# A change to a kernel

A Trainium2 kernel in Tile for eight cores. Each change is traced through the code before it is run; then its result is given, and at the end why.

## The inputs

From the reference program:

~~~python
kernel_name = 'mk_xattn_seq_d1_seqx_r4_cb2151'
~~~

The reference program's inputs, by name, type and shape, before any split over the cores:

~~~text
x: bfloat16 [128, 128, 256]
ctx_1024: bfloat16 [128, 128, 256]
L0_xattn_ln1_g: bfloat16 [256]
L0_xattn_ln1_b: bfloat16 [256]
L0_xattn_ln2_g: bfloat16 [256]
L0_xattn_ln2_b: bfloat16 [256]
L0_xattn_ln3_g: bfloat16 [256]
L0_xattn_ln3_b: bfloat16 [256]
L0_xattn_a1_wq: bfloat16 [256, 256]
L0_xattn_a1_wk: bfloat16 [256, 256]
L0_xattn_a1_wv: bfloat16 [256, 256]
L0_xattn_a1_wo: bfloat16 [256, 256]
L0_xattn_a1_bo: bfloat16 [256]
L0_xattn_a2_wq: bfloat16 [256, 256]
L0_xattn_a2_wk: bfloat16 [256, 256]
L0_xattn_a2_wv: bfloat16 [256, 256]
L0_xattn_a2_wo: bfloat16 [256, 256]
L0_xattn_a2_bo: bfloat16 [256]
L0_xattn_ff_w1: bfloat16 [256, 2048]
L0_xattn_ff_b1: bfloat16 [2048]
L0_xattn_ff_w2: bfloat16 [1024, 256]
L0_xattn_ff_b2: bfloat16 [256]
L0_xattn_d_q1: bfloat16 [1]
L0_xattn_d_k1: bfloat16 [1]
L0_xattn_d_v1: bfloat16 [1]
L0_xattn_d_w1: bfloat16 [1]
L0_xattn_d_q2: bfloat16 [1]
L0_xattn_d_k2: bfloat16 [1]
L0_xattn_d_v2: bfloat16 [1]
L0_xattn_d_w2: bfloat16 [1]
~~~

## The kernel

This version passes the check below. Parts that the changes do not touch are left out, as marked.

~~~python
from operator import itemgetter
import numpy as np
import concourse.bass as bass
import concourse.tile as tile
from concourse import mybir
from concourse.libnrt import PhysicalAddress, get_dma_mask_from_physical, logical_to_physical_core_id
from concourse.masks import make_identity
DT = mybir.dt
A = mybir.AluOpType
AF = mybir.ActivationFunctionType
F32, BF, F16, I8, I16, I32 = DT.float32, DT.bfloat16, DT.float16, DT.int8, DT.int16, DT.int32
NB = 16
NG = 4
D = 256
FF = 1024
KS = 4096.0
EPS = 1e-5
def input_shard_spec():
    return {}
def general_path(nc, tc, fb, ps, sp, x_all, c_all, out, W, vec, bo, dl, rdl, odv, par, epst, ident):
    out_r = out[:, :, :].rearrange("b p d -> (b p) d")
    def ptile(nm, dt=F32, n=512):
        return ps.tile([128, n], dt, name=nm, bufs=2)
    sc, rdw = [], []
    for a in range(2):
        s_ = fb.tile([128, 1], F32, name=f"fs{a}")
# ... lines 27 to 29 left out
    vz = fb.tile([128, 8, 48], BF, name="vz")
    nc.vector.memset(vz[:], 0.0)
    with tc.For_i(0, 128, 1) as b:
        rows = bass.ds(b * 128, 128)
        xb = fb.tile([128, D], BF, name="xb")
        nc.sync.dma_start(xb[:], x_all[rows, :])
        cb = fb.tile([128, D], BF, name="cb")
        nc.sync.dma_start(cb[:], c_all[rows, :])
        xf = fb.tile([128, D], F32, name="xf")
        nc.vector.tensor_copy(xf[:], xb[:])
        def tr(src, dst, gam=None, bet=None):
            tp = ptile("mm", BF, 1024)
            for k in range(2):
                nc.tensor.transpose(tp[:, k * 128:(k + 1) * 128], src[:, k * 128:(k + 1) * 128], ident[:])
            for k in range(2):
                if gam is None:
                    nc.vector.tensor_copy(dst[:, k, :], tp[:, k * 128:(k + 1) * 128])
                else:
                    nc.vector.tensor_scalar(out=dst[:, k, :], in0=tp[:, k * 128:(k + 1) * 128], scalar1=gam[:, k:k + 1],
                                            scalar2=bet[:, k:k + 1], op0=A.mult, op1=A.add)
        def ln(n, i):
            stt = fb.tile([128, 6], F32, name="fstt")
            nc.vector.bn_stats(out=stt[:], in_=xf[:])
            mv = fb.tile([128, 2], F32, name="fmv")
            nc.vector.bn_aggr(out=mv[:], in_=stt[:])
            lv = fb.tile([128, 1], F32, name="flv")
            nc.scalar.activation(lv[:], mv[:, 1:2], AF.Ln, bias=epst[:])
            rs = fb.tile([128, 1], F32, name="frs")
            nc.scalar.activation(rs[:], lv[:], AF.Exp, scale=-0.5)
            hn = fb.tile([128, D], BF, name="fhn")
            nc.vector.tensor_scalar(out=hn[:], in0=xf[:], scalar1=mv[:, 0:1], scalar2=rs[:], op0=A.subtract, op1=A.mult)
            hT = fb.tile([128, 2, 128], BF, name=f"fhT{n}")
# ... lines 62 to 64 left out
        cT = fb.tile([128, 2, 128], BF, name="fcT")
        tr(cb[:], cT)
        for a in range(2):
            hT = ln(a + 1, a)
            kvT = hT if a == 0 else cT
            def proj(w, src, rd):
                p = ptile("mm")
                for m in range(2):
                    for k in range(2):
                        nc.tensor.matmul(p[:, m * 128:(m + 1) * 128], lhsT=w[:, k, m * 128:(m + 1) * 128], rhs=src[:, k, :],
                                         start=(k == 0), stop=(k == 1))
                q8 = fb.tile([128, 2, 128], I8, name="fq8", bufs=2)
                nc.scalar.activation(q8[:], p[:, 0:256].rearrange("p (m n) -> p m n", m=2), AF.Identity, scale=rd)
                return q8
            q8 = proj(W[f"a{a + 1}_wq"], hT, rdl[:, 4 * a:4 * a + 1])
            qT = fb.tile([128, 2, 128], BF, name="fqT")
# ... lines 81 to 83 left out
            for pr in range(2):
                t = fb.tile([128, 2, 128], BF, name=f"fkT{pr}")
# ... lines 86 to 90 left out
            v8 = fb.tile([128, 256], I8, name="fv8")
# ... lines 92 to 94 left out
            sim = fb.tile([128, 16, 128], F32, name="fsim")
            for gq in range(4):
                S = sp.tile([128, 4, 128], F32, name="s0", offset=0)
# ... lines 98 to 102 left out
            red = fb.tile([128, 16], F32, name="fred", bufs=2)
# ... lines 104 to 106 left out
            sm = fb.tile([128, 16], F32, name="fsm")
            nc.vector.tensor_reduce(out=sm[:], in_=sim[:], axis=mybir.AxisListType.X, op=A.add)
            ri = fb.tile([128, 16], F32, name="fri")
            nc.vector.reciprocal(ri[:], sm[:])
            nc.vector.tensor_tensor(out=sim[:], in0=sim[:], in1=ri[:, :, None].to_broadcast([128, 16, 128]), op=A.mult)
            pi_ = fb.tile([128, 16, 128], I32, name="fpi")
            nc.vector.tensor_scalar(out=pi_[:], in0=sim[:], scalar1=rdl[:, 4 * a + 3:4 * a + 4], scalar2=None, op0=A.mult)
            pq = fb.tile([128, 16, 128], BF, name="fpq")
            nc.vector.tensor_scalar(out=pq[:], in0=pi_[:], scalar1=0.0, scalar2=255.0, op0=A.max, op1=A.min)
            pp = fb.tile([128, 16, 128], BF, name="fpp")
# ... lines 117 to 121 left out
            o = ps.tile([128, 2, 2, 128], F32, name="acc", bufs=2)
# ... lines 123 to 127 left out
            oT = fb.tile([128, 2, 128], BF, name="foT")
# ... lines 129 to 134 left out
        u = fb.tile([128, 8, 128], BF, name="fu")
        for j in range(8):
# ... lines 137 to 141 left out
            ge = fb.tile([128, 128], BF, name="fge")
# ... lines 143 to 148 left out
        yb = fb.tile([128, D], BF, name="fyb")
        nc.vector.tensor_tensor(out=yb[:], in0=p[:, 0:256], in1=xf[:], op=A.add)
        nc.sync.dma_start(out_r[rows, :], yb[:])
LAT = 0.16
class Buf:
    __slots__ = ("tag", "users", "t")
    def __init__(self, tag):
        self.tag, self.users, self.t = tag, [], None
class Op:
    __slots__ = ("name", "alts", "deps", "prio", "alloc", "uses", "lat", "mode", "gate", "end", "eng", "start", "hook", "seq", "ready", "pm")
RANK = itemgetter(1, 2)
def cls(name):
    n = 0
    while n < len(name) and name[n].isalpha():
        n += 1
    return name[:n] + name[name.index("_"):name.index("_") + 3] if name[:2] in ("pj", "pe") else name[:n]
class Plan:
    def __init__(self, bufs):
        self.ops, self.bufs, self.slack = [], bufs, SLACK
        self.prog, self.window, self.stop = 0, WIN, 32
    def op(self, name, alts, deps=(), prio=0.0, alloc=(), uses=(), lat=0.0, mode=None, gate=None, hook=None):
        o = Op()
        o.name, o.alts, o.prio, o.lat, o.mode, o.gate, o.hook = name, alts, prio, lat, mode, gate, hook
        o.deps = [d for d in deps if d is not None]
        o.alloc, o.uses = list(alloc), list(uses)
        o.end = o.eng = o.start = o.ready = None
        o.seq = len(self.ops)
        o.pm = {"qk": "R", "sm": "C", "av": "C"}.get(name[:2], "F")
        o.prio += PRI.get(cls(name), 0.0)
        for b in o.alloc + o.uses:
            b.users.append(o)
        self.ops.append(o)
        return o
    def run(self):
        free, live = {}, {t: [] for t in self.bufs}
        order, mode, pmode = [], "E", "F"
        wait, succ = {}, {}
        for o in self.ops:
            ds = {id(d): d for d in o.deps}
            wait[id(o)] = len(ds)
            for d in ds:
                succ.setdefault(d, []).append(o)
        todo = [o for o in self.ops if not wait[id(o)]]
        while todo:
            cand = {}
            for o in todo:
                if self.prog < self.stop and o.prio > self.prog + self.window:
                    continue
                if o.gate is not None and not o.gate():
                    continue
                t0, ok = 0.0, True
                for b in o.alloc:
                    lv, n = live[b.tag], self.bufs[b.tag]
                    if len(lv) >= n:
                        old = lv[-n]
                        if any(u.end is None for u in old.users):
                            ok = False
                            break
                        t0 = max([t0] + [u.end - u.lat + LAT for u in old.users])
                if not ok:
                    continue
                if o.ready is None:
                    o.ready = [max([0.0] + [d.end + (LAT if d.eng != a[0] else 0.0 if a[0] == "PE" else 0.08) for d in o.deps]) for a in o.alts]
                for t, (eng, dur, fn, *pen) in zip(o.ready, o.alts):
# ... lines 213 to 215 left out
                    if t0 > t:
                        t = t0
                    if eng == "ACT" and o.mode and o.mode != mode:
                        dur += max(0.0, 1.3 - max(0.0, t - free.get(eng, 0.0)))
                    if eng == "PE" and o.pm != pmode:
                        dur += 0.108
                        pen = [MPEN]
                    cand.setdefault(eng, []).append((t + (pen[0] if pen else 0.0), o.prio, o.seq, dur, o, fn, t))
            assert cand, ("stuck", [o.name for o in todo[:40]])
            pick = None
# ... lines 226 to 234 left out
            o.start, o.eng, free[eng] = t, eng, t + dur
            o.end = t + dur + o.lat
            if eng == "ACT" and o.mode:
                mode = o.mode
            if eng == "PE":
                pmode = o.pm
            for b in o.alloc:
                live[b.tag].append(b)
            todo.remove(o)
            for n in succ.get(id(o), ()):
                wait[id(n)] -= 1
                if not wait[id(n)]:
                    todo.append(n)
            if o.hook:
                o.hook()
            order.append((o, fn))
        self.span = max(o.end for o in self.ops)
        return order
def c_act(n, psum=True, ptr=0):
    return ((61 if psum else 112) + n + 112 * ptr) / 1200.0
def c_dve(n, mode=1, psum=False, ptr=0):
    return ((62 if psum else 66) + 58 * ptr + n / mode) / 960.0
def c_pe(cols, tiled=False):
    return cols / 1950.0 + 0.02
def phys_core(arm, d):
    pa = PhysicalAddress.from_phys(logical_to_physical_core_id(arm.logical + d, arm.node_id_4, trn_type="TRN2"), node_id=arm.node_id_4)
    assert pa.rid == arm.pa.rid
    return pa
def kernel(tc, ins, outs):
    nc = tc.nc
    P = "L0_xattn_"
    x_all = ins["x"][:, :, :].rearrange("b p d -> (b p) d")
    c_all = ins["ctx_1024"][:, :, :].rearrange("b p d -> (b p) d")
    out = outs[0]
    out_v = out[:, :, :].rearrange("(r b) p d -> p r b d", r=8)
    from contextlib import ExitStack
    with ExitStack() as st:
        cpool = st.enter_context(tc.tile_pool(name="cst", bufs=1))
        big = st.enter_context(tc.tile_pool(name="big", bufs=1))
        xu = st.enter_context(tc.tile_pool(name="xu", bufs=1))
        ek0 = st.enter_context(tc.tile_pool(name="ek0", bufs=1))
        wk = st.enter_context(tc.tile_pool(name="wk", bufs=2))
        fk = st.enter_context(tc.tile_pool(name="fk", bufs=2))
        at = st.enter_context(ExitStack())
        ak = at.enter_context(tc.tile_pool(name="ak", bufs=2))
        ps = st.enter_context(tc.tile_pool(name="ps", bufs=1, space=bass.MemoryType.PSUM))
        sp = st.enter_context(tc.tile_pool(name="sp", bufs=1, space=bass.MemoryType.PSUM))
        dr = st.enter_context(tc.tile_pool(name="dr", bufs=4, space=bass.MemoryType.DRAM))
        e0 = st.enter_context(ExitStack())
        BUFS = {"s00": 1, "s01": 1, "s10": 1, "s11": 1, "mm": 2, "acc": 2, "hn": 2, "hT": 4, "qT": 2, "kT0": 2, "kT1": 2, "cT": 2, "c_sb": 2,
                "q8": 4, "v8": 3, "e": 5, "rb": 4, "ti": 2, "pp": 3, "oT": 2, "u": 2, "ge": 3, "yo": 4, "ls": 2, "r": 2,
                "vp": 3}
        BUFS.update(zip(("e", "rb", "ti", "pp"), EB))
        pl = Plan(BUFS)
        op = pl.op
        ACT, DVE, POOL, PE, SP, NIL = "ACT", "DVE", "POOL", "PE", "SP", "NIL"
        W, vec = {}, {}
        pid = nc.sync.partition_id()
        xr = big.tile([128, NB, D], F32, name="xr")
        vps = [big.tile([128, 4, 8, 48], BF, name=f"vp{i}") for i in range(BUFS["vp"])]
        nvp = [0]
        dl_b = cpool.tile([128, 8], BF, name="dl_b")
        dl = cpool.tile([128, 8], F32, name="dl")
        rdl = cpool.tile([128, 8], F32, name="rdl")
        ident = cpool.tile([128, 128], BF, name="ident")
        par = cpool.tile([128, 2], F32, name="par")
        kmask = [cpool.tile([128, 2], F32, name=f"km{a}") for a in range(2)]
        odv = [cpool.tile([128, 1], F32, name=f"od{a}") for a in range(2)]
        mhalf = cpool.tile([128, 4], F32, name="mhalf")
        epst = cpool.tile([128, 1], F32, name="epst")
        zero = cpool.tile([128, 1], F32, name="zero")
        oneh = cpool.tile([128, 8, 32], BF, name="oneh")
        row0 = cpool.tile([128, 128], BF, name="row0")
        gi = cpool.tile([1, 1], I32, name="gi")
        gs = cpool.tile([1, 1], F32, name="gs")
        def load_delta(eng, i):
            nm = ("d_q1", "d_k1", "d_v1", "d_w1", "d_q2", "d_k2", "d_v2", "d_w2")[i]
            eng.dma_start(dl_b[:, i:i + 1], ins[P + nm][:].rearrange("(o k) -> o k", o=1).partition_broadcast(128))
        def conv_delta(a, lo, hi):
            nc.vector.tensor_copy(dl[:, lo:hi], dl_b[:, lo:hi])
            nc.vector.reciprocal(rdl[:, lo:hi], dl[:, lo:hi])
        def masks(a):
            cc = cpool.tile([128, 1], F32, name=f"cc{a}")
            nc.vector.tensor_tensor(out=cc[:], in0=dl[:, 4 * a:4 * a + 1], in1=dl[:, 4 * a + 1:4 * a + 2], op=A.mult)
            nc.vector.tensor_scalar(out=kmask[a][:], in0=par[:], scalar1=cc[:], scalar2=0.25 * KS, op0=A.mult, op1=A.mult)
        def mk_odv(a):
            nc.vector.tensor_tensor(out=odv[a][:], in0=dl[:, 4 * a + 2:4 * a + 3], in1=dl[:, 4 * a + 3:4 * a + 4], op=A.mult)
        def mk_guard():
            gv = cpool.tile([1, 4], F32, name="gv")
            for a in range(2):
                nc.vector.tensor_tensor(out=gv[:, a:a + 1], in0=dl[0:1, 4 * a:4 * a + 1], in1=dl[0:1, 4 * a + 1:4 * a + 2], op=A.mult)
                nc.vector.tensor_copy(gv[:, 2 + a:3 + a], dl[0:1, 4 * a + 3:4 * a + 4])
            gf = cpool.tile([1, 8], F32, name="gf")
            for k, (lo, lim, o_) in enumerate(((0, 36.0 / 65536.0, A.is_lt), (0, 1e-7, A.is_gt), (2, 1e-4, A.is_gt), (2, 1e3, A.is_lt))):
                nc.vector.tensor_scalar(out=gf[:, 2 * k:2 * k + 2], in0=gv[:, lo:lo + 2], scalar1=lim, scalar2=None, op0=o_)
            nc.vector.tensor_reduce(out=gs[:], in_=gf[:], axis=mybir.AxisListType.X, op=A.add)
        def setup_dve():
            nc.vector.memset(epst[:], EPS)
            nc.vector.memset(zero[:], 0.0)
            nc.vector.memset(mhalf[:], -0.5)
            for v in vps:
                nc.vector.memset(v[:, :, :, 16:32], 0.0)
        def setup_pool():
            make_identity(nc, ident[:])
            nc.gpsimd.memset(row0[:], 0.0)
            nc.gpsimd.memset(row0[0:1, :], 1.0)
            nc.gpsimd.memset(oneh[:], 0.0)
            for hh in range(8):
                nc.gpsimd.memset(oneh[:, hh, hh:hh + 1], 1.0)
            nc.gpsimd.memset(oneh[:, 0, 8:32], 1.0)
        pi = cpool.tile([128, 1], I32, name="pi")
        def setup_par():
            pa = cpool.tile([128, 1], I32, name="pa")
            nc.vector.tensor_scalar(out=pa[:], in0=pi[:], scalar1=16, scalar2=None, op0=A.bitwise_and)
            nc.vector.tensor_scalar(out=par[:, 1:2], in0=pa[:], scalar1=1.0 / 16, scalar2=None, op0=A.mult)
            nc.vector.tensor_scalar(out=par[:, 0:1], in0=par[:, 1:2], scalar1=-1.0, scalar2=1.0, op0=A.mult, op1=A.add)
        def load_vec(eng, nm, k):
            t = cpool.tile([128, k], BF, name="vb_" + nm)
            eng.dma_start(t[:], ins[P + nm][:].rearrange("(k p) -> p k", p=128))
            vec[nm] = (t, cpool.tile([128, k], F32, name="vf_" + nm))
        def cvt_vec(nm):
            t, f = vec[nm]
            nc.gpsimd.tensor_copy(f[:], t[:])
            vec[nm] = f
        def load_w(nm, k, n):
            t = W[nm] = cpool.tile([128, k, n], BF, name="w_" + nm)
            nc.sync.dma_start(t[:], ins[P + nm][:, :].rearrange("(k p) n -> p k n", p=128))
        bo = [cpool.tile([128, D], BF, name=f"bc{i}") for i in range(3)]
        def load_bc(i):
            nc.sync.dma_start(bo[i][:], ins[P + ("a1_bo", "a2_bo", "ff_b2")[i]][:].rearrange("(o k) -> o k", o=1).partition_broadcast(128))
        def dma(nm, fn, prio, kb, deps=(), alloc=(), uses=()):
            o = op(nm, [(SP, 0.45, fn)], deps, prio, lat=1.2, alloc=alloc, uses=uses)
            return op(nm + "_t", [("DQ", kb / 330.0, lambda: None)], [o], prio, lat=0.7, uses=tuple(alloc) + tuple(uses))
        pool_ = lambda nm, fn, dur, prio, deps=(), **k: op(nm, [(POOL, dur, fn)], deps, prio, **k)
        dve_ = lambda nm, fn, dur, prio, deps=(), **k: op(nm, [(DVE, dur, fn)], deps, prio, **k)
# ... lines 370 to 373 left out
        def load_x(g, ts):
            if g not in x_g:
                x_g[g] = xu.tile([128, 4, D], BF, name=f"x{g}", offset=2048 * g)
            n = len(ts)
            nc.sync.dma_start(x_g[g][:, ts[0]:ts[0] + n, :],
                              x_all[bass.ds(pid * 2048 + g * 512 + ts[0] * 128, n * 128), :].rearrange("(t p) d -> p t d", p=128))
# ... lines 380 to 385 left out
        def wload(nm, k, n, prio):
            w_op[nm] = dma(nm, lambda: load_w(nm, k, n), prio, k * n * 2 * 128 / 1024.0)
# ... lines 388 to 415 left out
        W["ff_w1"] = cpool.tile([128, 2, 2 * FF], BF, name="w_ff_w1")
        W["ff_w2"] = cpool.tile([128, 8, D], BF, name="w_ff_w2")
# ... lines 418 to 422 left out
        def tile_of(pool, L, key, buf, shape, dt):
            L[key] = pool.tile(shape, dt, name=buf, bufs=BUFS[buf])
        def layer_norm(i, g, prio, src_of, src_ops, parts=((0, 1, 2, 3),)):
            L = {}
# ... lines 427 to 433 left out
            for pi_, ts in enumerate(parts):
                n = len(ts)
                K = {}
                def stats(ts, K=K, n=n, first=True):
                    if first:
                        K["mv"] = wk.tile([128, n, 2], F32, name=f"mv{n}", bufs=6)
                    for t in ts:
                        stt = wk.tile([128, 6], F32, name="stt", bufs=4)
                        nc.vector.bn_stats(out=stt[:], in_=src_of(t))
                        nc.vector.bn_aggr(out=K["mv"][:, t - K["t0"], :], in_=stt[:])
# ... lines 444 to 449 left out
                def rstd_pool(K=K, n=n):
                    ve = wk.tile([128, n], F32, name="ve", bufs=4)
                    nc.gpsimd.tensor_scalar(out=ve[:], in0=K["mv"][:, :, 1], scalar1=EPS, scalar2=None, op0=A.add)
                    rs = K["rs"] = wk.tile([128, n], F32, name="rsp", bufs=6)
                    nc.gpsimd.tensor_tensor(out=rs[:], in0=ve[:], in1=mhalf[:, 0:n], op=A.pow)
                    nb = wk.tile([128, n], F32, name="nb", bufs=4)
                    nc.gpsimd.tensor_tensor(out=nb[:], in0=K["mv"][:, :, 0], in1=rs[:], op=A.mult)
                    K["nn"] = wk.tile([128, n], F32, name="nn", bufs=6)
                    nc.gpsimd.tensor_scalar(out=K["nn"][:], in0=nb[:], scalar1=-1.0, scalar2=None, op0=A.mult)
                def rstd_act(K=K, n=n):
                    lv = wk.tile([128, n], F32, name="lv", bufs=2)
                    nc.scalar.activation(lv[:], K["mv"][:, :, 1], AF.Ln, bias=epst[:])
                    K["rs"] = wk.tile([128, n], F32, name="rs", bufs=2)
                    nc.scalar.activation(K["rs"][:], lv[:], AF.Exp, scale=-0.5)
# ... lines 464 to 469 left out
                    def ap_pool(t=t, K=K):
                        k = t - K["t0"]
                        nc.gpsimd.tensor_scalar(out=L["hn"][:, t, :], in0=src_of(t), scalar1=K["rs"][:, k:k + 1],
                                                scalar2=K["nn"][:, k:k + 1], op0=A.mult, op1=A.add)
                    def ap_dve(t=t, K=K, fast=fast):
                        k = t - K["t0"]
                        if fast:
                            nc.vector.tensor_scalar(out=L["hn"][:, t, :], in0=src_of(t), scalar1=K["mv"][:, k, 0:1],
                                                    scalar2=K["rs"][:, k:k + 1], op0=A.subtract, op1=A.mult)
                        else:
                            nc.vector.tensor_scalar(out=L["hn"][:, t, :], in0=src_of(t), scalar1=K["rs"][:, k:k + 1],
                                                    scalar2=K["nn"][:, k:k + 1], op0=A.mult, op1=A.add)
# ... lines 482 to 488 left out
                T = {}
                def tr(ts=ts, T=T, n=n):
                    T["tp"] = ps.tile([128, 2, n * 128], BF, name="mm", bufs=BUFS["mm"])
                    for k in range(2):
                        for t in ts:
                            nc.tensor.transpose(T["tp"][:, k, (t - ts[0]) * 128:(t - ts[0] + 1) * 128], L["hn"][:, t, k * 128:(k + 1) * 128], ident[:])
                to = op(f"tr{i}{g}{pi_}", [(PE, c_pe(n * 256), tr)], [applied[t] for t in ts] + [o_id], prio + 0.5, alloc=[btp], uses=[bhn])
                evs = []
                for k in range(2):
                    def ev(eng, k=k, ts=ts, T=T, n=n):
                        gam, bet = vec[f"ln{i + 1}_g"][:, k:k + 1], vec[f"ln{i + 1}_b"][:, k:k + 1]
                        dst = L["hT"][:, k, ts[0] * 128:(ts[0] + n) * 128]
                        if eng == ACT:
                            nc.scalar.activation(dst, T["tp"][:, k, :], AF.Identity, scale=gam, bias=bet)
                        else:
                            nc.vector.tensor_scalar(out=dst, in0=T["tp"][:, k, :], scalar1=gam, scalar2=bet, op0=A.mult, op1=A.add)
# ... lines 505 to 511 left out
                def ab(eng, t=t):
                    eng.tensor_tensor(out=xr[:, 4 * g + t, :], in0=src_of(t), in1=bo[i][:], op=A.add)
# ... lines 514 to 516 left out
        def proj(a, g, wn, L, key, bsrc, deps_of, m, prio, part, di):
            n, c0 = len(part) * 128, part[0] * 128
            bmm, bq = Buf("mm"), Buf("q8")
            T = {}
            def mm():
                T["p"] = ps.tile([128, 512], F32, name="mm", bufs=BUFS["mm"])
                for k in range(2):
                    nc.tensor.matmul(T["p"][:, :n], lhsT=W[wn][:, k, m * 128:(m + 1) * 128], rhs=L[key][:, k, c0:c0 + n],
                                     start=(k == 0), stop=(k == 1))
            def ev(eng):
                T["q8"] = ak.tile([128, 512], I8, name="q8", bufs=BUFS["q8"])
                rd = rdl[:, di:di + 1]
                if eng == ACT:
                    nc.scalar.activation(T["q8"][:, :n], T["p"][:, :n], AF.Identity, scale=rd)
                else:
                    nc.vector.tensor_scalar(out=T["q8"][:, :n], in0=T["p"][:, :n], scalar1=rd, scalar2=None, op0=A.mult)
# ... lines 533 to 542 left out
        def prep(a, g, prio):
# ... lines 544 to 557 left out
            else:
                kv, kvkey, kprio = {}, "cT", prio - 1.5
                bc, bkv, btp = Buf("c_sb"), Buf("cT"), Buf("mm")
                def lc():
                    kv["c"] = ak.tile([128, 4, D], BF, name="c_sb", bufs=BUFS["c_sb"])
                    nc.sync.dma_start(kv["c"][:], c_all[bass.ds(pid * 2048 + g * 512, 512), :].rearrange("(t p) d -> p t d", p=128))
                lo = dma(f"c{g}", lc, prio - 3, 256, [d_pid], alloc=[bc])
                def tr():
                    kv["tp"] = ps.tile([128, 2, 512], BF, name="mm", bufs=BUFS["mm"])
                    for k in range(2):
                        for t in range(4):
                            nc.tensor.transpose(kv["tp"][:, k, t * 128:(t + 1) * 128], kv["c"][:, t, k * 128:(k + 1) * 128], ident[:])
# ... lines 570 to 577 left out
            G = {}
            bqT, bk0, bk1, bvp = Buf("qT"), Buf("kT0"), Buf("kT1"), Buf("vp")
            def alloc():
                for nm, dt in (("qT", BF), ("kT0", F16), ("kT1", F16)):
                    G[nm] = ak.tile([128, 2, 512], dt, name=nm, bufs=BUFS[nm])
                G["vp"] = vps[nvp[0] % BUFS["vp"]]
                nvp[0] += 1
# ... lines 585 to 588 left out
            for h_, part in enumerate(parts):
# ... lines 590 to 594 left out
                        def kc(eng, T=T, n=n, c0=c0, m=m, pr=pr):
                            dst, sc = G[f"kT{pr}"][:, m, c0:c0 + n], kmask[a][:, pr:pr + 1]
                            if eng == ACT:
                                nc.scalar.activation(dst, T["q8"][:, :n], AF.Identity, scale=sc)
                            elif eng == POOL:
                                nc.gpsimd.tensor_scalar(out=dst, in0=T["q8"][:, :n], scalar1=sc, scalar2=zero[:], op0=A.mult, op1=A.add)
                            else:
                                nc.vector.tensor_scalar(out=dst, in0=T["q8"][:, :n], scalar1=sc, scalar2=None, op0=A.mult)
# ... lines 603 to 607 left out
                    def qc(eng, T=T, n=n, c0=c0, m=m):
                        eng.tensor_copy(G["qT"][:, m, c0:c0 + n], T["q8"][:, :n])
# ... lines 610 to 613 left out
                for tt in range(part[0] // 2, (part[-1] + 1) // 2):
                    bmm, bv8, T = Buf("mm"), Buf("v8"), {}
                    def vm(tt=tt, T=T):
                        T["p"] = ps.tile([128, 512], F32, name="mm", bufs=BUFS["mm"])
                        for t2 in range(2):
                            t = 2 * tt + t2
                            for k in range(2):
                                nc.tensor.matmul(T["p"][:, t2 * 256:(t2 + 1) * 256], lhsT=kv[kvkey][:, k, t * 128:(t + 1) * 128],
                                                 rhs=W[f"a{a + 1}_wv"][:, k, :], start=(k == 0), stop=(k == 1))
                    def ve(eng, T=T):
                        T["v8"] = ak.tile([128, 512], I8, name="v8", bufs=BUFS["v8"])
                        rd = rdl[:, 4 * a + 2:4 * a + 3]
                        if eng == ACT:
                            nc.scalar.activation(T["v8"][:], T["p"][:], AF.Identity, scale=rd)
                        else:
                            nc.vector.tensor_scalar(out=T["v8"][:], in0=T["p"][:], scalar1=rd, scalar2=None, op0=A.mult)
# ... lines 630 to 635 left out
                        def vc(eng, t=t, t2=t2, T=T):
                            dst = G["vp"][:, t, :, :].rearrange("p q (a c) -> p q a c", a=3)
                            eng.tensor_copy(dst[:, :, 0:3:2, :], T["v8"][:, t2 * 256:(t2 + 1) * 256].rearrange("p (q a c) -> p q a c", a=2, c=16))
                        us[t]["vdeps"].append(op(f"vc{a}{g}{t}", [(POOL, 0.34, lambda vc=vc: vc(nc.gpsimd)), (DVE, 0.34, lambda vc=vc: vc(nc.vector), PEN[0])][:1 if PO[3] else 2],
                                                 [e_, al, o_sd], vpr + 0.1, uses=[bv8, bvp]))
        S_ = {"burst": None, "qk": 0, "gel": 0}
        can_qk = lambda: S_["burst"] is None
        can_exp = lambda: S_["gel"] == 0 and S_["burst"] is None
        def bump(k, v):
            def f():
                S_[k] += v
            return f
        last_qk = [None]
        def exp_done():
            S_["qk"] -= 1
            pl.prog += 0.5
        def unit(i):
# ... lines 653 to 659 left out
            def qk(hs):
                S = u["S"]
                for h in hs:
                    S[h] = sp.tile([128, 2, 4, 128], F32, name=f"s{h}", offset=4096 * h)
                for hh in range(4):
                    m, pr = hh // 2, hh % 2
                    for gq in range(2 * hs[0], 2 * hs[-1] + 2):
                        nc.tensor.matmul(S[gq // 2][:, gq % 2, hh, :], lhsT=G[f"kT{pr}"][32 * gq:32 * gq + 32, m, b4 * 128:(b4 + 1) * 128],
                                         rhs=G["qT"][32 * gq:32 * gq + 32, m, b4 * 128:(b4 + 1) * 128], start=True, stop=True)
            def ex(h):
                nc.scalar.activation(u["e"][:, 2 * h:2 * h + 2, :, :], u["S"][h][:], AF.Exp, scale=1.0 / KS)
            def qk_hook(n):
                def f():
                    S_["qk"] += n
                return f
# ... lines 675 to 681 left out
        def pair(p):
# ... lines 683 to 686 left out
            T = {}
            def sums():
                T["sm"] = ps.tile([128, 128], F32, name="acc", bufs=BUFS["acc"])
                for bb, u in enumerate(us):
                    for hh in range(4):
                        k = 4 * bb + hh
                        for gq in range(4):
                            nc.tensor.matmul(T["sm"][32 * gq:32 * gq + 32, :], lhsT=oneh[:, k, :], rhs=u["e"][:, gq, hh, :],
                                             start=(k == 0), stop=(k == 7), tile_position=(0, 32 * gq))
            def lnr1():
                T["ls"] = ak.tile([128, 128], F32, name="ls", bufs=BUFS["ls"])
                nc.scalar.activation(T["ls"][:], T["sm"][:], AF.Ln, scale=dl[:, 4 * a + 3:4 * a + 4])
            def lnr2():
                T["r"] = ak.tile([128, 128], BF, name="r", bufs=BUFS["r"])
                nc.scalar.activation(T["r"][:], T["ls"][:], AF.Exp, scale=-1.0)
            def rdma():
                T["rd"] = dr.tile([128, 128], BF, name="rd")
                nc.sync.dma_start(T["rd"][:], T["r"][:])
            o = op(f"sm{p}", [(PE, c_pe(1024), sums)], us[0]["ex"] + us[1]["ex"] + [o_id], i1 + 0.3, alloc=[bsm], uses=[u["be"] for u in us])
            o = op(f"lnr{p}", [(ACT, 0.25, lnr1)], [o, o_cd2], i1 + 0.2, alloc=[bls], uses=[bsm], mode="E", gate=can_exp)
            o = op(f"lns{p}", [(ACT, 0.2, lnr2)], [o], i1 - 1.0, alloc=[br], uses=[bls], mode="E", gate=can_exp)
            o = dma(f"rd{p}", rdma, i1, 32, [o], uses=[br])
            pps = []
            for bb, u in enumerate(us):
                brb, bti, bpp = Buf("rb"), Buf("ti"), Buf("pp")
                def rbd(bb=bb, u=u):
                    u["rb"] = ak.tile([128, 2048], BF, name="rb", bufs=BUFS["rb"])
                    nc.sync.dma_start(u["rb"][:].rearrange("p (g n) -> p g n", g=4),
                                      T["rd"][:].rearrange("(o g x) i -> o g (x i)", o=1, g=4)[:, :, bb * 512:(bb + 1) * 512].partition_broadcast(128))
                def ti(eng, u=u):
                    u["ti"] = ak.tile([128, 2048], I16, name="ti", bufs=BUFS["ti"])
                    eng.tensor_tensor(out=u["ti"][:], in0=u["e"][:].rearrange("p a b c -> p (a b c)"), in1=u["rb"][:], op=A.mult)
                def pq(u=u):
                    u["pp"] = ak.tile([128, 4, 4, 128], BF, name="pp", bufs=BUFS["pp"])
                    nc.vector.tensor_scalar(out=u["pp"][:].rearrange("p a b c -> p (a b c)"), in0=u["ti"][:], scalar1=255.0, scalar2=None, op0=A.min)
                r = dma(f"rb{p}{bb}", rbd, i1 + 0.1 * bb, 512, [o], alloc=[brb])
                t = op(f"ti{p}{bb}", [(DVE, 1.14, lambda ti=ti: ti(nc.vector)), (POOL, 4.75, lambda ti=ti: ti(nc.gpsimd), PEN[5])], [r], i1 + 1 + 0.1 * bb, alloc=[bti], uses=[brb, u["be"]])
                pps.append(dve_(f"pp{p}{bb}", pq, 0.61, i1 + 1 + 0.1 * bb, [t], alloc=[bpp], uses=[bti]))
                u["bpp"] = bpp
            bo_, boT, bmm = Buf("acc"), Buf("oT"), Buf("mm")
            def av():
                o_ = T["o"] = ps.tile([128, 2, 2, 128], F32, name="acc", bufs=BUFS["acc"])
                for bb, u in enumerate(us):
                    for m in range(2):
                        for pr in range(2):
                            for gq in range(4):
                                nc.tensor.matmul(o_[32 * gq:32 * gq + 32, m, bb, :], lhsT=G["vp"][:, u["b"] % 4, m * 4 + gq, pr * 16:pr * 16 + 32],
                                                 rhs=u["pp"][:, gq, m * 2 + pr, :], start=(pr == 0), stop=(pr == 1), tile_position=(0, 32 * gq))
            def oev(eng):
                T["oT"] = ak.tile([128, 2, 256], BF, name="oT", bufs=BUFS["oT"])
                src = T["o"][:].rearrange("p m b i -> p m (b i)")
                if eng == ACT:
                    nc.scalar.activation(T["oT"][:], src, AF.Identity, scale=odv[a][:])
                else:
                    nc.vector.tensor_scalar(out=T["oT"][:], in0=src, scalar1=odv[a][:], scalar2=None, op0=A.mult)
            def wo():
                T["p"] = ps.tile([128, 512], F32, name="mm", bufs=BUFS["mm"])
                for bb in range(2):
                    dst = T["p"][:, bb * 256:(bb + 1) * 256]
                    for m in range(2):
                        nc.tensor.matmul(dst, lhsT=T["oT"][:, m, bb * 128:(bb + 1) * 128], rhs=W[f"a{a + 1}_wo"][:, m, :],
                                         start=(m == 0), stop=(m == 1 and not BPE[a]))
                    if BPE[a]:
                        nc.tensor.matmul(dst, lhsT=row0[:], rhs=bo[a][:], start=False, stop=True)
            def res():
                b = us[0]["b"]
                old = x_g[g][:, b % 4:b % 4 + 2, :] if a == 0 and BPE[0] else xr[:, b:b + 2, :]
                nc.vector.tensor_tensor(out=xr[:, b:b + 2, :], in0=T["p"][:].rearrange("p (a b) -> p a b", a=2), in1=old, op=A.add)
            t0 = us[0]["b"] % 4
            o = op(f"av{p}", [(PE, c_pe(1024), av)], pps + us[0]["vdeps"] + us[1]["vdeps"], i1 + 1.5, alloc=[bo_], uses=[us[0]["bpp"], us[1]["bpp"], us[0]["bvp"]])
            o = op(f"oT{p}", [(ACT, c_act(512, True, 1), lambda: oev(ACT)), (DVE, c_dve(512, 1, True, 1), lambda: oev(DVE), PEN[2])], [o, o_od[a]], i1 + 1.5,
                   alloc=[boT], uses=[bo_])
            o = op(f"wo{p}", [(PE, c_pe(1536 if BPE[a] else 1024), wo)], [o, w_op[f"a{a + 1}_wo"], bo_op[a], o_id], i1 + 1.6, alloc=[bmm], uses=[boT])
            o = dve_(f"res{p}", res, 0.61, i1 + 1.6, [o, xr_op[g, t0], xr_op[g, t0 + 1]], uses=[bmm])
            xr_op[g, t0] = xr_op[g, t0 + 1] = o
            return o
        YO, cch, cc_st = {}, {}, ExitStack()
        pool_ops = []
        def open_cc(k):
            if k:
                cc_st.close()
                at.close()
                ek1 = e0.enter_context(tc.tile_pool(name="ek1", bufs=1, reuse_waits="tile"))
                cch["every"] += [ek1.tile([128, 8, 2, D], BF, name=f"ev{c}") for c in range(4, 8)]
            else:
                cch["every"] = [ek0.tile([128, 8, 2, D], BF, name=f"ev{c}") for c in range(4)]
            cch["cc"] = cc_st.enter_context(tc.collective(replica_groups=[list(range(8))], shared_outs=[e_[:] for e_ in cch["every"][4 * k:4 * k + 4]], sems=4 + k, alternate_barrier_sems=True))
        def send(c, k, bs, si):
            cc, ev = cch["cc"], cch["every"][k]
            b0, nb = bs[0], len(bs)
            for arm in tc.SwitchCoreId([mybir.EngineType.Pool], n=512):
                rank = arm.logical % 8
                first = phys_core(arm, -rank)
                mask = get_dma_mask_from_physical(arm.pa.phys, first.phys)
                cc.remote_dma(ev[:, rank, b0:b0 + nb, :].rearrange("p t d -> p (t d)"), YO[c][:, b0:b0 + nb, :].rearrange("p t d -> p (t d)"),
                              remote_sem=cc.sems[si], pid=first.pnc, routing_id=first.rid, dma_engine_mask=mask)
                if rank == 0:
                    masks = [get_dma_mask_from_physical(phys_core(arm, r).phys, first.phys) for r in range(8)]
                    cc.wait_inc(cc.sems[si], sum(bin(m).count("1") for m in masks), acquire=[ev[:, :, b0:b0 + nb, :]])
        def store(c, k, bb):
            with tc.If(pid == 0):
                nc.sync.dma_start(out_v[:, :, 2 * c + bb, :], cch["every"][k][:, :, bb, :])
        def ff_group(g, n, prio, opened, ts):
            nt = len(ts)
            N = nt * 128
# ... lines 792 to 795 left out
            ua = op(f"ua{tag}", [(NIL, 0, lambda: U.update(u=xu.tile([128, 8, 512], BF, name="u", bufs=2, offset=0)))], hs, prio + 0.9, alloc=[bu])
            prev = None
            for j in range(8):
                jx, bg, T = j % 2, Buf("ge"), {}
                bsg, bsa = Buf(f"s0{jx}"), Buf(f"s1{jx}")
                def f1(q_, j=j, jx=jx, T=T):
                    T[q_] = sp.tile([128, 512], F32, name=f"s{q_}{jx}", offset=4096 * q_ + 2048 * jx)
                    mt = j + (0 if q_ else 8)
                    for k in range(2):
                        nc.tensor.matmul(T[q_][:, :N], lhsT=W["ff_w1"][:, k, mt * 128:(mt + 1) * 128],
                                         rhs=L["hT"][:, k, c0:c0 + N], start=(k == 0), stop=(k == 1))
                def h1():
                    S_["gel"] += 1
                    S_["burst"] = tag
                def h2(j=j):
                    if j == 7:
                        S_["burst"] = None
                og = op(f"fg{tag}{j}", [(PE, c_pe(2 * N), lambda f1=f1: f1(0))], hs + [w_op["ff_w1", 0], w_op["ff_w1", 1], prev], prio + 1.0 + 0.01 * j, alloc=[bsg], uses=[bhT],
                        gate=(lambda: S_["qk"] == 0 and S_["burst"] is None) if j == 0 else None, hook=h1)
                oa = prev = op(f"fa{tag}{j}", [(PE, c_pe(2 * N), lambda f1=f1: f1(1))], [og], prio + 1.005 + 0.01 * j, alloc=[bsa], uses=[bhT], hook=h2)
                def gl(j=j, jx=jx, T=T):
                    T["ge"] = fk.tile([128, 512], BF, name="ge", bufs=BUFS["ge"])
                    nc.scalar.activation(T["ge"][:, :N], T[0][:, :N], AF.Gelu, bias=vec["ff_b1"][:, 8 + j:9 + j])
                def mu(j=j, jx=jx, T=T):
                    nc.vector.scalar_tensor_tensor(out=U["u"][:, j, :N], in0=T[1][:, :N], scalar=vec["ff_b1"][:, j:j + 1],
                                                   in1=T["ge"][:, :N], op0=A.add, op1=A.mult)
                o = op(f"gl{tag}{j}", [(ACT, c_act(N, True, 1), gl)], [og, v_op["ff_b1"]], prio - 8.0, alloc=[bg], uses=[bsg], mode="G", hook=bump("gel", -1))
                us_.append(dve_(f"mu{tag}{j}", mu, c_dve(N, 1, True, 1), prio - 8.0, [o, oa, ua], uses=[bg, bsa, bu]))
            for t2 in range(nt // 2):
                c, k, bmm, byo, T = 2 * g + ts[0] // 2 + t2, n + t2, Buf("mm"), Buf("yo"), {}
                def f2(bb, t2=t2, T=T):
                    if bb == 0:
                        T["p"] = ps.tile([128, 512], F32, name="mm", bufs=BUFS["mm"])
                    t = 2 * t2 + bb
                    for k in range(8):
                        nc.tensor.matmul(T["p"][:, bb * 256:(bb + 1) * 256], lhsT=U["u"][:, k, t * 128:(t + 1) * 128],
                                         rhs=W["ff_w2"][:, k, :], start=(k == 0), stop=(k == 7))
                fp, fine = prio + F2OFF, k == 7
                o2 = op(f"f2{c}", [(PE, c_pe(2048), lambda f2=f2: f2(0))], us_ + [w_op["ff_w2", 0], w_op["ff_w2", 1]], fp, alloc=[bmm], uses=[bu])
                o3 = op(f"f3{c}", [(PE, c_pe(2048), lambda f2=f2: f2(1))], [o2], fp, uses=[bu, bmm])
                for n_, bs in enumerate(((0,), (1,)) if fine else ((0, 1),)):
                    nb = len(bs)
                    def yo(c=c, T=T, bs=bs, nb=nb):
                        if bs[0] == 0:
                            YO[c] = fk.tile([128, 2, D], BF, name="yo", bufs=BUFS["yo"])
                        b0 = bs[0]
                        nc.vector.tensor_tensor(out=YO[c][:, b0:b0 + nb, :], in0=T["p"][:, b0 * 256:(b0 + nb) * 256].rearrange("p (a b) -> p a b", a=nb),
                                                in1=xr[:, 2 * c + b0:2 * c + b0 + nb, :], op=A.add)
                    o = dve_(f"yo{c}", yo, 0.07 + nb * 0.27, fp + 0.1 * n_, [o2 if bs == (0,) else o3] + [res[ts[0] + 2 * t2 + b_] for b_ in bs],
                             alloc=[byo] if bs[0] == 0 else [], uses=[bmm] + ([byo] if bs[0] else []))
                    o = op(f"send{c}", [(POOL, 0.3, lambda c=c, k=k, bs=bs, si=k % 4 + n_: send(c, k, bs, si))], [o, opened[k // 4]], fp + 0.1 * n_, lat=3.0, uses=[byo])
                    for bb in bs:
                        x_ = dma(f"out{c}{bb}", lambda c=c, k=k, bb=bb: store(c, k, bb), fp + 0.1 * n_, 512, [o])
                        if k < 4:
                            pool_ops.append(x_)
        opened = [op("cc0", [(NIL, 0, lambda: open_cc(0))], prio=-99), None]
        done_pairs = []
        for k, (a, g) in enumerate(ORDER):
            prep(a, g, 4 * k - LEAD)
            for i in range(4 * k, 4 * k + 4):
                unit(i)
            done_pairs += [pair(2 * k), pair(2 * k + 1)]
        ffo = [g for a, g in ORDER if a == 1]
        for n, g in enumerate(ffo):
            if n == 2:
                opened[1] = op("cc1", [(NIL, 0, lambda: open_cc(1))], [o for o in pl.ops if o.name[:2] != "cc"] and (done_pairs + pool_ops), 30)
            pr = 4 * ORDER.index((1, g)) + FFOFF[n]
            if n < 3:
                ff_group(g, 2 * n, pr, opened, (0, 1, 2, 3))
            else:
                ff_group(g, 6, pr, opened, (0, 1))
                ff_group(g, 7, pr + 1, opened, (2, 3))
        dve_("gfin", lambda: nc.vector.tensor_copy(gi[:], gs[:]), 0.07, 40, done_pairs + [o_gd])
        order = pl.run()
        SPAN[0] = (pl.span, pl)
        engs = {mybir.EngineType.PE, mybir.EngineType.Activation, mybir.EngineType.DVE, mybir.EngineType.Pool, mybir.EngineType.SP}
        with tc.manual_schedule(engines=engs):
            mode = "E"
            for o, fn in order:
                if o.mode == "E" and mode == "G":
                    nc.scalar.preload_act_table_set("natural_log_exp_and_others")
                mode = o.mode or mode
                fn()
        cc_st.close()
        n_ok = nc.values_load(gi[0:1, 0:1], min_val=0, max_val=8)
        e0.close()
        with tc.If(n_ok < 8) as _:
            with tc.tile_pool(name="fb", bufs=1) as fb:
                general_path(nc, tc, fb, ps, sp, x_all, c_all, out, W, vec, bo, dl, rdl, odv, par, epst, ident)
ORDER = [(0, 0), (0, 1), (0, 2), (0, 3), (1, 0), (1, 1), (1, 2), (1, 3)]
LEAD = 7.0
FFOFF = (6, 13, 12, 12)
SPAN = [None]
PEN = [0.1, 0.1, 0.1, 0.7, 0.5, 3]
F2OFF = 8
PO = [1, 1, 1, 1, 0]
PRI = {'lnr': -7.0, 'ex': -2.0, 'fg': 1.5, 'av': 3.5, 'ab': 1.0, 'ctr': 13.5, 'st': -1.0, 'ti': 2.0, 'pp': 4.0, 'tr': 6.0, 'yo': -26.0, 'pe_wk': 6.0, 'sm': -1.5, 'gl': 0.0, 'pj_wk': -3.5, 'pe_wq': -3.5, 'qc': 4.0, 'mu': 1.5, 'vc': 3.0, 'res': 0.0, 'oT': 2.0, 'rs': -14.5, 'pj_wq': 4.0, 'wo': -1.0, 'vm': 1.0, 'ap': 5.0, 'cT': 1.5, 'kc': 5.0, 've': 1.5, 'f': 16.5, 'hT': 1.0, 'qk': 4.5}
EB = (7, 4, 2, 3)
HOFF = 0.5
MPEN = 0.1
QK4 = 0
BPE = [1, 0]
WIN, SLACK = 10, 0.1
~~~

## The check

Each version is built for the chip and then run in the instruction-level simulator with its race detector on. The run must end, and the outputs must be finite and agree with the reference within bounds. A version can fail by a data race, a semaphore race, a deadlock, NaN or inf, wrong values, a read of memory that it has not written, or a refusal by the build. The simulator fills memory that was never written with NaN and refuses most reads of bytes that still belong to an earlier tile. Tile gives a tile its slot at its first write; tiles of one tag take their slots in the order in which the code first writes them, while other ready work may be reordered; a deadlock over slots is found when the kernel is built. The race detector takes semaphore waits and drains, with what follows from them, as order. Queue order serves between TensorE's matmuls and transposes, except in the row-tile case below; on another engine it does not order a compute instruction's write after an earlier compute instruction's read, whatever the distance. It also counts as data races, when nothing orders them, two engines on one PSUM bank and 32-partition quadrant, reads included; two matmuls from different row tiles of one tiling mode into one bank and quadrant; and two Pool instructions in which different Q7 cores both read or both write the same 16 partitions, the cores being counted from each operand's start partition. A wait on an engine's compute instruction covers its earlier compute instructions. Most reads of SBUF or PSUM bytes last written under another tensor's name are refused, padding included.

## Change 1, to the kernel above

~~~diff
--- before.py
+++ after.py
@@ -266,13 +266,13 @@
     x_all = ins["x"][:, :, :].rearrange("b p d -> (b p) d")
     c_all = ins["ctx_1024"][:, :, :].rearrange("b p d -> (b p) d")
     out = outs[0]
-    out_v = out[:, :, :].rearrange("(r b) p d -> p r b d", r=8)
+    out_v = out[:, :, :].rearrange("(r b) p d -> r b p d", r=8)
     from contextlib import ExitStack
     with ExitStack() as st:
         cpool = st.enter_context(tc.tile_pool(name="cst", bufs=1))
         big = st.enter_context(tc.tile_pool(name="big", bufs=1))
         xu = st.enter_context(tc.tile_pool(name="xu", bufs=1))
-        ek0 = st.enter_context(tc.tile_pool(name="ek0", bufs=1))
+        ed = st.enter_context(tc.tile_pool(name="ed", bufs=1, space=bass.MemoryType.DRAM))
         wk = st.enter_context(tc.tile_pool(name="wk", bufs=2))
         fk = st.enter_context(tc.tile_pool(name="fk", bufs=2))
         at = st.enter_context(ExitStack())
@@ -761,16 +761,9 @@
             xr_op[g, t0] = xr_op[g, t0 + 1] = o
             return o
         YO, cch, cc_st = {}, {}, ExitStack()
-        pool_ops = []
-        def open_cc(k):
-            if k:
-                cc_st.close()
-                at.close()
-                ek1 = e0.enter_context(tc.tile_pool(name="ek1", bufs=1, reuse_waits="tile"))
-                cch["every"] += [ek1.tile([128, 8, 2, D], BF, name=f"ev{c}") for c in range(4, 8)]
-            else:
-                cch["every"] = [ek0.tile([128, 8, 2, D], BF, name=f"ev{c}") for c in range(4)]
-            cch["cc"] = cc_st.enter_context(tc.collective(replica_groups=[list(range(8))], shared_outs=[e_[:] for e_ in cch["every"][4 * k:4 * k + 4]], sems=4 + k, alternate_barrier_sems=True))
+        def open_cc():
+            ev = cch["every"] = [ed.tile([8, 128, 2, D], BF, name=f"ev{c}") for c in range(8)]
+            cch["cc"] = cc_st.enter_context(tc.collective(replica_groups=[list(range(8))], shared_outs=[e_[:] for e_ in ev], sems=9))
         def send(c, k, bs, si):
             cc, ev = cch["cc"], cch["every"][k]
             b0, nb = bs[0], len(bs)
@@ -778,14 +771,14 @@
                 rank = arm.logical % 8
                 first = phys_core(arm, -rank)
                 mask = get_dma_mask_from_physical(arm.pa.phys, first.phys)
-                cc.remote_dma(ev[:, rank, b0:b0 + nb, :].rearrange("p t d -> p (t d)"), YO[c][:, b0:b0 + nb, :].rearrange("p t d -> p (t d)"),
+                cc.remote_dma(ev[rank, :, b0:b0 + nb, :].rearrange("p t d -> p (t d)"), YO[c][:, b0:b0 + nb, :].rearrange("p t d -> p (t d)"),
                               remote_sem=cc.sems[si], pid=first.pnc, routing_id=first.rid, dma_engine_mask=mask)
                 if rank == 0:
                     masks = [get_dma_mask_from_physical(phys_core(arm, r).phys, first.phys) for r in range(8)]
                     cc.wait_inc(cc.sems[si], sum(bin(m).count("1") for m in masks), acquire=[ev[:, :, b0:b0 + nb, :]])
         def store(c, k, bb):
             with tc.If(pid == 0):
-                nc.sync.dma_start(out_v[:, :, 2 * c + bb, :], cch["every"][k][:, :, bb, :])
+                nc.sync.dma_start(out_v[:, 2 * c + bb, :, :], cch["every"][k][:, :, bb, :])
         def ff_group(g, n, prio, opened, ts):
             nt = len(ts)
             N = nt * 128
@@ -843,12 +836,10 @@
                                                 in1=xr[:, 2 * c + b0:2 * c + b0 + nb, :], op=A.add)
                     o = dve_(f"yo{c}", yo, 0.07 + nb * 0.27, fp + 0.1 * n_, [o2 if bs == (0,) else o3] + [res[ts[0] + 2 * t2 + b_] for b_ in bs],
                              alloc=[byo] if bs[0] == 0 else [], uses=[bmm] + ([byo] if bs[0] else []))
-                    o = op(f"send{c}", [(POOL, 0.3, lambda c=c, k=k, bs=bs, si=k % 4 + n_: send(c, k, bs, si))], [o, opened[k // 4]], fp + 0.1 * n_, lat=3.0, uses=[byo])
+                    o = op(f"send{c}", [(POOL, 0.3, lambda c=c, k=k, bs=bs, si=k + n_: send(c, k, bs, si))], [o, opened], fp + 0.1 * n_, lat=3.0, uses=[byo])
                     for bb in bs:
-                        x_ = dma(f"out{c}{bb}", lambda c=c, k=k, bb=bb: store(c, k, bb), fp + 0.1 * n_, 512, [o])
-                        if k < 4:
-                            pool_ops.append(x_)
-        opened = [op("cc0", [(NIL, 0, lambda: open_cc(0))], prio=-99), None]
+                        dma(f"out{c}{bb}", lambda c=c, k=k, bb=bb: store(c, k, bb), fp + 0.1 * n_, 512, [o])
+        opened = op("cc0", [(NIL, 0, open_cc)], prio=-99)
         done_pairs = []
         for k, (a, g) in enumerate(ORDER):
             prep(a, g, 4 * k - LEAD)
@@ -857,8 +848,6 @@
             done_pairs += [pair(2 * k), pair(2 * k + 1)]
         ffo = [g for a, g in ORDER if a == 1]
         for n, g in enumerate(ffo):
-            if n == 2:
-                opened[1] = op("cc1", [(NIL, 0, lambda: open_cc(1))], [o for o in pl.ops if o.name[:2] != "cc"] and (done_pairs + pool_ops), 30)
             pr = 4 * ORDER.index((1, g)) + FFOFF[n]
             if n < 3:
                 ff_group(g, 2 * n, pr, opened, (0, 1, 2, 3))
~~~

### Trace

1. The hunks in order.
- `out_v` changes from `p r b d` to `r b p d`.
- SBUF pool `ek0` goes; DRAM pool `ed`, bufs=1, comes.
- `open_cc(k)` becomes `open_cc()`: eight DRAM tiles `ev0..ev7` of `[8,128,2,D]`, one collective, `sems=9`. The calls `cc_st.close()`, `at.close()`, pool `ek1`, `reuse_waits` and `alternate_barrier_sems` go.
- `send` indexes `ev[rank, :, b0:b0+nb, :]`.
- `store` reads DRAM and writes DRAM.
- The semaphore index becomes `k + n_`; `pool_ops` goes.
- `opened` is one op, and op `cc1` goes.

2. Shapes. `out` has 128 batches, so `(r b)` with r=8 gives b=16. `out_v[:, 2*c+bb, :, :]` is [8,128,256]. For c=0, bb=0 it is index 0; c=3, bb=1 gives 7; c=7, bb=1 gives 15. The source `every[k][:, :, bb, :]` is [8,128,256], with r, p and d in the same order. Batch 16r+2c+bb is block 2c+bb of core r, which is what `send` places at `rank`. The values land as before. The last dimension is 512 B contiguous on both sides, and a sync DMA may go DRAM to DRAM.

3. `send`. The destination `ev[rank, :, 0:2, :]` merges to [128,512]; for k=7, `nb`=1 gives [128,256] with row step 512. The source `YO[c]` has the same shapes. The slowest dimension is 128 on both sides, as before. Is a remote write into HBM possible at all? The Trainium skill's hang page speaks of a remote DMA into HBM as a case of its own, so the mechanism exists. What `tc.collective` asks of a DRAM `shared_outs` is not printed and stays open.

4. Semaphores. k runs 0..7: n=0 gives 0,1; n=1 gives 2,3; n=2 gives 4,5; then 6 and 7. `fine` holds at k=7 only, with n_=0 and 1, so the indices are 7 and 8. The last index is 8, and `sems=9` covers 0..8. Each index is used by one `wait_inc`, whose sum is still the bits of the eight masks. No reuse occurs, so the removed second set takes no needed wait with it. `alternate_barrier_sems` served a collective opened after another; only one is left.

5. Order of reads and writes. `wait_inc(..., acquire=[ev[:, :, b0:b0+nb, :]])` names the half or whole that `store` then reads under the same tile name. For k=7, index 7 covers half 0 and index 8 covers half 1; store bb=0 follows the first send and bb=1 the second. Every rank writes its own slice of `ev`, so all eight slices are written before the read. The eight tiles are distinct, so none is reused. This closes on the `acquire` list.

6. The removed `at.close()`. Which pool does `at` hold? `ak = at.enter_context(tc.tile_pool(name="ak", bufs=2))`. Formerly `open_cc(1)` closed it, `ek1` took its space, and `e0.close()` before `general_path` gave that back. Now nothing closes `at` before `st` ends; `e0` is empty. So `ak` is still open when `tc.tile_pool(name="fb", bufs=1)` opens. The `If` is a runtime branch, so the builder must place `fb` in any case. A byte sum is needed.

7. `ak` per partition:
- q8 4×512=2048, v8 3×512=1536
- e 7×4096=28672, rb 4×4096=16384, ti 2×4096=8192, pp 3×4096=12288 (`EB` = 7,4,2,3)
- oT 2×1024=2048, ls 1024, r 512
- qT, kT0, kT1 3×4096=12288; cT 4096, c_sb 4096.

Total 93184. The allocations of e and cT are left out; their sizes follow from their indexing and operands.

8. The other open pools.
- `big`: xr 16384 + vp 3×3072=9216, total 25600.
- `xu`: two `u` slots of 8192 from offset 0, 16384, with x tiles inside that range.
- `fk`: ge 3072 + yo 4096 = 7168.
- hn 2×2048 and hT 4×2048: 12288, in whichever SBUF pool `layer_norm` uses.
- `wk` small tags: about 1400.
- `cst`: eight attention weights 8192, ff_w1 8192, ff_w2 4096, bo 1536, ident/oneh/row0 1024, small tiles padded to 32 B about 1100, total about 24100.

Sum with `ak`: 93184+25600+16384+7168+12288+1400+24100 = 180124.

9. Cross-check against the passing code. `ek0` held 4×8192=32768, so 180124+32768=212892, against 224 KiB less 16 KiB, about 208 KiB. It comes to about that, so the estimate agrees with the passing build.

10. `fb`, from printed lines:
- vz 768, xb 512, cb 512, xf 1024, fhn 512
- fhT1, fhT2 1024; fcT 512
- fq8 2×256=512, fqT 512, fkT0/1 1024, fv8 256
- fsim 8192, fpi 8192, fpq 4096, fpp 4096
- foT 512, fu 2048, fge 256, fyb 512
- fsm, fri, fred 256; fs0, fs1, fstt, fmv, flv, frs 192.

Total 35520, and the left-out lines can only add, such as an fhT for the feed-forward norm.

11. With the change: 180124+35520 = 215644, against about 208 KiB. The excess is about 2652 bytes. Dropping `ek0` released 32768, less than the 35520 that `fb` asks for. If the passing code had more than about 2.7 KiB to spare, this would fit; the sum in step 9 leaves almost nothing, though it includes inferred sizes.

12. Does `fb` replace any closed pool? `cc_st.close()` ends the collective, whose buffers are in DRAM, and `e0.close()` closes an empty stack. No SBUF returns. The suspicion stands on the printed lines.

13. PSUM is unaffected: `ps` and `sp` stay open as before and no tag there changes. During the scheduled part SBUF only shrinks.

14. Weighing. Shapes, the nine semaphores and the acquire regions close. The DRAM form of `shared_outs` is an open, smaller risk, also at build time. The strongest fault is that `ak` stays open while `fb` is allocated, overrunning SBUF by roughly 2.6 KiB on every schedule. The forecast is a build refusal for lack of space; the thin margin and the inferred sizes are the main doubt.

Verdict before the run: the build refuses it (chance of passing: 24 in 100).

### Result

The version was refused by the build.

~~~text
ValueError: Not enough space for pool "fb" with 35.1875 kb per partition, max_allocated=0 in MemoryType.SB. There was 32.03125 kb per partition left
Pool allocated at kernel.py:1029
~~~

## Trying a fix

Step 6 found this: no line closes `at` before `fb`. The message asks 35.1875 KiB, 36032 bytes, against 32.03125 KiB, 32800 bytes, so 3232 are missing. The 512 bytes above step 10's sum are likely a third fhT. Closing `at` beside `e0.close()` supplies the space.

~~~diff
--- before.py
+++ after.py
@@ -868,4 +868,5 @@
         cc_st.close()
         n_ok = nc.values_load(gi[0:1, 0:1], min_val=0, max_val=8)
+        at.close()
         e0.close()
         with tc.If(n_ok < 8) as _:
~~~

By step 7's sum, `ak` returns about 93184 bytes, far more than the 3232 missing. No SBUF pool opened after `ak` is still open, and `cc_st` is closed first, so the close is in order. `fb` then waits for the last uses of `ak` tiles, all earlier. The main remaining risk is one that the refusal may have hidden: what the collective and `remote_dma` ask of a DRAM destination. Chance of passing: 66 in 100.

The patched version passed the check.

The run confirms that closing `at` before `fb` makes room, and that the collective and `remote_dma` take the DRAM tiles in this check; the patched version was not run on a chip. It does not test the guess of a third `fhT`, which rests on left-out lines. The patch cures the fault and gives up no part of the change. `e0` stays as an empty stack that could go.

## Why change 1 failed

The deciding rule is that of the build's message: a pool must fit in the space that the pools still open leave, and a runtime `tc.If` does not exempt a pool inside it. Before the change, the `at.close()` in `open_cc(1)` kept these lines safe: `ek1` was opened after it, and `e0.close()` gave that space back before `general_path`.

On a chip. The build refuses this version, so no program exists and nothing reaches a chip.

The trace in hindsight. The forecast was right, by the real cause. Steps 6 and 11 decided it.

Step 13, "During the scheduled part SBUF only shrinks", is false. With step 7's sum for `ak`, about 152,400 bytes were in use after the old `open_cc(1)` (about 212,800 − 93184 + 32768), while the new version keeps about 180,000.

Step 14, "roughly 2.6 KiB", is low: 3232 bytes is 3.16 KiB. Step 11's 2652 took `fb` 512 bytes too small, and step 8's 180124 has estimated small tags and inferred sizes. Step 11's doubt about the margin is settled: 32 bytes were spare before the change.

Step 3's doubt about DRAM `shared_outs` is settled for the check by the patched version, which keeps them and passes.

To carry over. When a change removes or moves a call that closed a pool or an ExitStack, list which pools are still open at each later pool, and add up their bytes against what that pool needs, conditional fallback code included.
